# A change to a kernel

A Trainium2 kernel in raw Bass. Each change is traced through the code before it is run; then its result is given, and at the end why.

## The inputs

From the reference program:

~~~python
kernel_name = 'mk_dlrm_tower_d1_rec_r8_a25f33'
~~~

The reference program's inputs, by name, type and shape:

~~~text
dense_ctx: float32 [512, 16]
ids: int32 [512, 32]
tbl_0: float32 [125000, 64]
tbl_1: float32 [125000, 64]
tbl_2: float32 [125000, 64]
tbl_3: float32 [1250, 64]
tbl_4: float32 [1000, 64]
tbl_5: float32 [12500, 64]
tbl_6: float32 [12500, 64]
tbl_7: float32 [12500, 64]
tbl_8: float32 [1250, 64]
tbl_9: float32 [1250, 64]
tbl_10: float32 [1000, 64]
tbl_11: float32 [1250, 64]
tbl_12: float32 [1250, 64]
tbl_13: float32 [1000, 64]
tbl_14: float32 [1250, 64]
tbl_15: float32 [1250, 64]
tbl_16: float32 [1000, 64]
tbl_17: float32 [1250, 64]
tbl_18: float32 [1250, 64]
tbl_19: float32 [1000, 64]
tbl_20: float32 [1250, 64]
tbl_21: float32 [1250, 64]
tbl_22: float32 [1250, 64]
tbl_23: float32 [1250, 64]
tbl_24: float32 [1250, 64]
tbl_25: float32 [12500, 64]
tbl_26: float32 [1250, 64]
tbl_27: float32 [12500, 64]
tbl_28: float32 [12500, 64]
tbl_29: float32 [1250, 64]
tbl_30: float32 [12500, 64]
tbl_31: float32 [1250, 64]
W_top1: float32 [272, 512]
b_top1: float32 [512]
W_top2: float32 [512, 256]
b_top2: float32 [256]
W_top3: float32 [256, 1]
L0_rec_W0: float32 [128, 1024]
L0_rec_b0: float32 [128]
L0_rec_W1: float32 [128, 4096]
L0_rec_b1: float32 [128]
~~~

## The kernel

This version passes the check below. Lines that stand in the diff are not repeated here, as marked.

~~~python
import concourse.bass as bass
from concourse import mybir
from contextlib import ExitStack
import numpy as np
B = 512
M = 32
D = 64
O = 128
HALF = M // 2
SHIFTS = 4
LAST = 4
PAIRS = SHIFTS * HALF + LAST
GRAM = HALF // 2
COLS = PAIRS + GRAM + 1
VCOLS = PAIRS + 1
# ... lines 16 to 24 stand in the diff
DENSE = 16
BANK = 512
W1_PARTS = (0, 2, 8, 16, 24, 32)
def build(nc, table, ids, base, w1t, w0p, w0x, w0g, cin_b, top1, top1d, top2, top3, b_top, dense, out):
    F32, I32 = mybir.dt.float32, mybir.dt.int32
    ALU, ACT = mybir.AluOpType, mybir.ActivationFunctionType
    with ExitStack() as ctx:
        def sb(name, cols, dt=F32):
            return ctx.enter_context(nc.sbuf_tensor(name, [128, cols], dt))
        def sem(name):
            return ctx.enter_context(nc.semaphore(name))
# ... lines 36 to 45 stand in the diff
        w0p_sb = sb("w0p_sb", 4 * VCOLS)
# ... lines 47 to 56 stand in the diff
        top1_at, top1d_at = 0, 2 * TOP1
        top2_at = top1d_at + 128
        dense_at = top2_at + 4 * TOP2
        z_at = dense_at + B
        hid1, hid2 = prod[0:2], prod[2]
        psum = ctx.enter_context(nc.psum_tensor("psum", [128, 8 * BANK], F32))
        def bank(n, col=0, cols=BANK, part=0, parts=128):
            return psum[part:part + parts, n * BANK + col:n * BANK + col + cols]
        XT = 0
# ... lines 66 to 71 stand in the diff
        W_BANKS = (ACC, ACC + 1, SPARE)
        ids_in_sb = sem("ids_in_sb")
        w0p_in_sb, w0x_in_sb = sem("w0p_in_sb"), sem("w0x_in_sb")
        w1_in_sb = [sem(f"w1_in_sb{n}") for n in range(len(W1_PARTS) - 1)]
        small_in_sb = sem("small_in_sb")
        top_in_sb = sem("top_in_sb")
# ... lines 78 to 84 stand in the diff
        prod_ready = sem("prod_ready")
        fills_ready = sem("fills_ready")
        w0_ready = sem("w0_ready")
# ... lines 88 to 102 stand in the diff
        stored = sem("stored")
        W_PARTS = [(16, 17, 19, 21), (21, 22, 24, 26), (26, 28, 30, 32)]
        TOP_DMAS = 3 + 2 * TOP1 // 128
        W_ROWS = 10
        V_GROUPS = -(-VCOLS // 4)
        COPIER = [n % 3 // 2 for n in range(V_GROUPS)]
        def wait(eng, s, n):
            if n > 0:
                eng.wait_ge(s, n)
        block = ctx.enter_context(nc.Block())
        @block.sync
        def _(sp):
            sp.dma_start(at(t_sb, ids_in, [[1, idx.shape[1]]]).bitcast(I32), ids).then_inc(ids_in_sb, 16)
            sp.dma_start(at(t_sb, pair_in, [[1, 2 * 4 * VCOLS]]), w0p).then_inc(w0p_in_sb, 16)
            for n, (x0, x1) in enumerate(zip(W1_PARTS, W1_PARTS[1:])):
                sp.dma_start(w1_sb[:, x0 * O:x1 * O], w1t[:, x0 * O:x1 * O]).then_inc(w1_in_sb[n], 16)
            sp.dma_start(cin_bias[:, 0:2], cin_b).then_inc(small_in_sb, 16)
            sp.dma_start(top_bias[:, :], b_top).then_inc(small_in_sb, 16)
            sp.wait_ge(u_done, 2 * M)
            sp.dma_start(w0g_sb[:, :], w0g).then_inc(w0g_in_sb, 16)
            sp.dma_start(w1_sb[:, top1_at:top1_at + 2 * TOP1], top1).then_inc(top_in_sb, 16)
            sp.dma_start(w1_sb[:, top2_at:top2_at + 4 * TOP2], top2).then_inc(top_in_sb, 16)
            sp.dma_start(top3_sb[:, :], top3).then_inc(top_in_sb, 16)
            for j in range(TOP1 // 128):
                sp.dma_start(w1_sb[32 * j:32 * j + DENSE, top1d_at:top1d_at + 128], top1d[:, 128 * j:128 * (j + 1)])\
                    .then_inc(top_in_sb, 16)
                sp.dma_start(w1_sb[32 * j:32 * j + DENSE, dense_at:dense_at + B], dense).then_inc(top_in_sb, 16)
            sp.wait_ge(l3_ready, 2)
            row = prod[3][:, :].ap[0][0]
# ... lines 132 to 143 stand in the diff
                c = (s * TILES + 2 * t) * D
# ... lines 145 to 152 stand in the diff
                pe.wait_ge(prod_ready, 2 * u + g + 1)
            for n in range(2):
                wait(pe, t_copied[n], copied(n, 4 * u + v - 1))
            for n in range(2):
                for p in range(2):
                    j = 4 * (v % 2) + 2 * p + n
                    x, y = (SUB // 2 * g + j) * 2 * M + HALF, 4 * j * COLS
# ... lines 160 to 204 stand in the diff
            for e in range(2):
                if part in (None, e):
                    last = dve.tensor_tensor(at(p, e * COLS, [[2 * COLS, SUB], [HALF, SHIFTS], [1, HALF]]),
                                             at(x, x0, [[M, SUB], [0, SHIFTS], [1, HALF]]),
                                             at(x, x0 + SHIFTS * e, [[M, SUB], [1, SHIFTS], [1, HALF]]), ALU.mult)
            if part in (None, 2):
                last = dve.tensor_tensor(at(p, SHIFTS * HALF, [[2 * COLS, SUB], [COLS, 2], [1, LAST]]),
                                         at(x, x0, [[M, SUB], [LAST, 2], [1, LAST]]),
                                         at(x, x0 + HALF // 2, [[M, SUB], [LAST, 2], [1, LAST]]), ALU.mult)
                last.then_inc(prod_ready, 1)
            return last
        def weight_products(pe, x):
            if x in W1_PARTS:
                pe.wait_ge(w1_in_sb[W1_PARTS.index(x)], 16)
            k, y = divmod(x, HALF)
            w = w1_sb[:, x * O:(x + 1) * O]
            if x == 0:
                pe.wait_ge(w0_ready, 1)
            wait(pe, u_cross, x - 1)
            pe.matmul(bank(W_BANKS[2 * x % 3], 0, 4 * VCOLS), w, w0p_sb[:, :], start=True, stop=True)\
                .then_inc(u_done, 1)
            c = (2 * k * HALF + y) * HALF
            if x == 0:
                pe.wait_ge(w0_ready, 2)
            wait(pe, u_pairs, x)
            pe.matmul(bank(W_BANKS[(2 * x + 1) % 3], 0, HALF * HALF), w, w0x_sb[:, c:c + HALF * HALF],
                      start=True, stop=True).then_inc(u_done, 1)
        def copy_pairs(act, x):
            act.wait_ge(u_done, 2 * x + 1)
            src = at(psum, W_BANKS[2 * x % 3] * BANK, [[VCOLS, 4], [1, VCOLS]])
            act.activation(at(t_sb, coef_t_at + x, [[M, 4], [128, VCOLS]]), src, ACT.Copy).then_inc(u_pairs, 1)
        def copy_cross(dve, x):
            dve.wait_ge(u_done, 2 * x + 2)
            dve.tensor_copy(cross[:, x * HALF * HALF:(x + 1) * HALF * HALF],
                            bank(W_BANKS[(2 * x + 1) % 3], 0, HALF * HALF)).then_inc(u_cross, 1)
        XS, KS = HALF * HALF, HALF ** 3
        def add_cross(eng, e, i, k, dims, src, src_dims):
            dst = coef_t_at + i * 128 + 2 * M * e + HALF + HALF * k
            return eng.tensor_tensor(at(t_sb, dst, dims), at(t_sb, dst, dims), at(cross, src, src_dims), ALU.add)
        def fold_first(eng, shifts, step):
            for e in range(2):
                mine = [s for s in shifts if s // SHIFTS == e]
                for k in range(2 if mine else 0):
                    last = add_cross(eng, e, mine[0] % SHIFTS * HALF, k,
                                     [[HALF * 128, len(mine)], [128, HALF], [1, HALF]],
                                     k * KS + mine[0] * HALF, [[HALF, len(mine)], [XS, HALF], [1, HALF]])
            for e in range(2 if 0 in shifts else 0):
                last = add_cross(eng, e, SHIFTS * HALF, 0, [[HALF, 2], [128, LAST], [1, HALF]],
                                 LAST * e * XS + HALF // 2 * HALF, [[KS, 2], [XS, LAST], [1, HALF]])
            last.then_inc(step, 1)
        def fold_second(eng, shifts, step):
            for s in shifts:
                e, i = divmod(s, SHIFTS)
                for h, n in ((0, HALF - s), (HALF - s, s)) if s else ():
                    last = add_cross(eng, e, i * HALF + h, 0, [[HALF, 2], [128, n], [1, HALF]],
                                     (h + s) % HALF * XS + (HALF - s) * HALF, [[KS, 2], [XS, n], [1, HALF]])
            for e in range(2 if 0 in shifts else 0):
                last = add_cross(eng, e, SHIFTS * HALF, 0, [[HALF, 2], [128, LAST], [1, HALF]],
                                 (HALF // 2 + LAST * e) * XS + HALF // 2 * HALF, [[KS, 2], [XS, LAST], [1, HALF]])
            last.then_inc(step, 1)
        def transpose_coef(pe, n):
            if n < HALF and n % 4 == 0:
                pe.wait_ge(fold_step, 2 + n // 4)
            if n >= 4:
                pe.wait_ge(coef_ready[COPIER[n - 4]], COPIER[:n - 3].count(COPIER[n - 4]))
            for i in range(4 * n, min(4 * n + 4, VCOLS)):
# ... lines 271 to 309 stand in the diff
            pool.wait_ge(ident_zero, 1)
# ... lines 311 to 320 stand in the diff
                    pool.indirect_dma_start(rows[:, c:c + D], None, table[:, :],
                                            bass.IndirectOffsetOnAxis(ap=idx[:, g:g + 1], axis=0))\
                        .then_inc(gathered[s], 16)
        @block.tensor
        def _(pe):
            pe.wait_ge(ident_ready, 1)
            for n in range(10):
                pe.matmul(bank(TG, 0, 128), ident[:, :], ident[:, :], start=True, stop=True)
# ... lines 329 to 382 stand in the diff
                                     start=False, stop=(n == 1))
                    if n == 1:
                        last.then_inc(l1_done, 1)
            for j in range(TOP2 // 128):
                for n in range(TOP1 // 128):
                    if j == 0:
                        pe.wait_ge(l1_ready, n + 1)
                    c = top2_at + n * TOP2 + 128 * j
                    last = pe.matmul(bank(ACC + j), w1_sb[:, c:c + 128],
                                     hid1[n // 2][:, n % 2 * B:(n % 2 + 1) * B], start=(n == 0), stop=(n == 3))
                last.then_inc(l2_done, 1)
            for n in range(TOP2 // 128):
                pe.wait_ge(l2_ready, n + 1)
                for j in range(4):
                    c = n * B + j * B // 4
                    last = pe.matmul(bank(L3, 0, B // 4, 32 * j, 1), top3_sb[:, n:n + 1],
                                     hid2[:, c:c + B // 4], start=(n == 0), stop=(n == 1), tile_position=(0, 32 * j))
            last.then_inc(l3_done, 1)
        @block.scalar
        def _(act):
            def pairs(start, end):
                for x in range(start, end):
# ... lines 405 to 462 stand in the diff
                               bias=top_bias[:, j:j + 1]).then_inc(l1_ready, 1)
            for j in range(TOP2 // 128):
                act.wait_ge(l2_done, j + 1)
                act.activation(hid2[:, j * B:(j + 1) * B], bank(ACC + j), ACT.Relu,
                               bias=top_bias[:, 4 + j:5 + j]).then_inc(l2_ready, 1)
            act.wait_ge(l3_done, 1)
            for j in range(2):
                last = act.activation(at(prod[3], 0, [[1, B // 4]], 32 * j, 1), bank(L3, 0, B // 4, 32 * j, 1), ACT.Copy)
            last.then_inc(l3_ready, 1)
        @block.vector
        def _(dve):
            dve.wait_ge(ids_in_sb, 32)
            n = idx.shape[1]
            dve.tensor_tensor(idx[:, :], at(t_sb, ids_in, [[1, n]]).bitcast(I32),
                              at(t_sb, base_in, [[1, n]]).bitcast(I32), ALU.add).then_inc(idx_ready, 1)
            dve.wait_ge(w0p_in_sb, 16)
            n = 4 * VCOLS
            dve.tensor_tensor(w0p_sb[:, :], t_sb[:, pair_in:pair_in + n], t_sb[:, pair_in + n:pair_in + 2 * n],
                              ALU.add).then_inc(w0_ready, 1)
            dve.wait_ge(w0x_in_sb, 16)
            n = HALF * HALF
            dve.tensor_tensor(at(w0x_sb, 0, [[2 * n, 2], [n, 2], [1, n]]), at(t_sb, cross_in, [[n, 2], [0, 2], [1, n]]),
                              at(t_sb, cross_in + 2 * n, [[n, 2], [0, 2], [1, n]]), ALU.add).then_inc(w0_ready, 1)
            def cross_copies(start, end):
                for x in range(start, end):
                    copy_cross(dve, x)
            for n in range(8):
                cross_copies(n, n + 1)
                last = dve.memset(at(prod[n // 2], COLS * (1 + SUB * (n % 2)) - 1, [[COLS, SUB]]), 1.0)
            last.then_inc(fills_ready, 1)
# ... lines 493 to 513 stand in the diff
            dve.wait_ge(fold_step, 1)
            for i in range(SHIFTS):
# ... lines 516 to 533 stand in the diff
            last.then_inc(l3_ready, 1)
def _pairs():
    out = np.zeros((2, 2, PAIRS, 2), np.int64)
    for e in range(2):
        for k in range(2):
            at = [(h, (h + s) % HALF) for s in range(SHIFTS * e, SHIFTS * (e + 1)) for h in range(HALF)]
            at += [(h, h + HALF // 2) for h in range(LAST * e, LAST * (e + 1))]
            out[e, k] = np.array(at) + HALF * k
    return out.reshape(4, PAIRS, 2)
def kernel(**inputs):
    import concourse.bacc as bacc
    from concourse import mybir as _mybir
    from concourse.bass_utils import run_bass_kernel_spmd
# ... lines 547 to 553 stand in the diff
    pairs = _pairs()
    w0p = np.zeros((O, 2, 4, VCOLS), w0.dtype)
    w0p[:, 0, :, :PAIRS] = w0[:, pairs[..., 0], pairs[..., 1]]
    other = pairs[..., 0] != pairs[..., 1]
    w0p[:, 1, :, :PAIRS][:, other] = w0[:, pairs[..., 1], pairs[..., 0]][:, other]
    w0p[:, 0, 0, PAIRS] = a["L0_rec_b0"]
    lo, hi = slice(0, HALF), slice(HALF, M)
    w0x = np.stack([w0[:, lo, hi], w0[:, hi, lo], w0[:, hi, lo].transpose(0, 2, 1), w0[:, lo, hi].transpose(0, 2, 1)], axis=1)
    w0g = w0.reshape(O, M, 2, 2, GRAM).transpose(3, 2, 1, 4, 0).reshape(128, GRAM * O)
    arrays = {
        "table": np.concatenate(tables, axis=0),
        "ids": ids,
        "base": base,
        "w1t": w1.transpose(2, 1, 0).reshape(O, M * O),
        "w0p": w0p.reshape(O, -1),
        "w0x": w0x.reshape(O, -1),
        "w0g": w0g,
        "cin_b": np.stack([a["L0_rec_b0"], a["L0_rec_b1"]], axis=1),
        "top1": a["W_top1"][:2 * O].reshape(2, O, TOP1).transpose(1, 0, 2).reshape(O, -1),
        "top1d": a["W_top1"][2 * O:],
        "top2": a["W_top2"].reshape(4, 128, TOP2).transpose(1, 0, 2).reshape(128, -1),
        "top3": a["W_top3"].reshape(2, 128).T,
        "b_top": np.concatenate([a["b_top1"].reshape(4, 128), a["b_top2"].reshape(2, 128)], axis=0).T,
        "dense": a["dense_ctx"].T,
    }
    arrays = {name: np.ascontiguousarray(x) for name, x in arrays.items()}
    nc = bacc.Bacc("TRN2", target_bir_lowering=False, num_devices=1)
    args = [nc.dram_tensor(name, x.shape, _mybir.dt.from_np(x.dtype), kind="ExternalInput").ap()
            for name, x in arrays.items()]
    out = nc.dram_tensor("out", (4, B // 4), _mybir.dt.float32, kind="ExternalOutput").ap()
    build(nc, *args, out)
    r = run_bass_kernel_spmd(nc, [arrays], core_ids=[0])
    return r.results[0]["out"].reshape(B, 1)
~~~

## The check

Each version is built for the chip and then run in the instruction-level simulator with its race detector on. The run must end, and the outputs must be finite and agree with the reference within bounds. A version can fail by a data race, a semaphore race, a deadlock, NaN or inf, wrong values, a read of memory that it has not written, or a refusal by the build. The simulator fills memory that was never written with NaN and refuses most reads of bytes that still belong to an earlier tile.

## Change 1, to the kernel above

~~~diff
--- before.py
+++ after.py
@@ -16,9 +16,10 @@
 UNIT = 32
 SUB = UNIT // 2
 GROUP = 8
-UNITS = 4
-CHUNK = UNIT * UNITS
-CHUNKS = B // CHUNK
+UNITS = B // UNIT
+SLOTS = 8
+ROW_SLOTS = 4
+AHEAD = 4
 PER_GATHER = 128 // M
 TILES = UNIT // PER_GATHER
 TOP1, TOP2 = 512, 256
@@ -36,10 +37,10 @@
         def at(t, col, dims, part=0, parts=128):
             row = t[:, :].ap[0][0]
             return bass.AP(t[:, :].tensor, part * row + col, [[row, parts]] + dims)
-        t_sb = sb("t_sb", 2 * COLS * CHUNK)
+        t_sb = sb("t_sb", SLOTS * COLS * UNIT)
         coef = sb("coef", VCOLS * O)
-        coef_t_at = COLS * CHUNK
-        rows = sb("rows", UNITS * TILES * D)
+        coef_t_at = SLOTS // 2 * COLS * UNIT
+        rows = sb("rows", ROW_SLOTS * TILES * D)
         prod = [sb(f"prod{n}", SUB // 2 * 4 * COLS) for n in range(4)]
         xx = [sb(f"xx{n}", SUB * 2 * M) for n in range(2)]
         w1_sb = sb("w1_sb", M * O)
@@ -47,10 +48,12 @@
         w0x_sb = sb("w0x_sb", 2 * 2 * HALF * HALF)
         w0g_sb = w0x_sb
         ident = sb("ident", 128)
+        fold4 = sb("fold4", 3 * UNIT)
+        acc_sb = [sb(f"acc_sb{n}", 2 * O) for n in range(2)]
         cin_bias = sb("cin_bias", 4)
         top_bias = sb("top_bias", 6)
         top3_sb = sb("top3_sb", 2)
-        idx = sb("idx", UNITS * CHUNKS * TILES, I32)
+        idx = sb("idx", UNITS * TILES, I32)
         cross = coef
         pair_in, cross_in, base_in = 0, 2 * 4 * VCOLS, 2 * 4 * VCOLS + 4 * HALF * HALF
         ids_in = base_in + idx.shape[1]
@@ -66,6 +69,7 @@
         SPARE = 1
         TG = 2
         ACC = 6
+        Z = SPARE
         L1 = XT
         L3 = TG + 2
         C_BANKS = (ACC, ACC + 1, SPARE, TG)
@@ -78,7 +82,7 @@
         w0g_in_sb = sem("w0g_in_sb")
         idx_ready = sem("idx_ready")
         ident_zero, ident_ready = sem("ident_zero"), sem("ident_ready")
-        gathered = [sem(f"gathered{s}") for s in range(UNITS)]
+        gathered = [sem(f"gathered{s}") for s in range(ROW_SLOTS)]
         xt_done = sem("xt_done")
         xx_ready = sem("xx_ready")
         gram_ready = sem("gram_ready")
@@ -88,15 +92,16 @@
         bias_ready = sem("bias_ready")
         t_done = sem("t_done")
         t_copied = [sem(f"t_copied{p}") for p in range(2)]
-        cin1_done = sem("cin1_done")
-        t_free = sem("t_free")
+        cin_done = sem("cin_done")
+        acc_copied = sem("acc_copied")
+        z_done, z_copied = sem("z_done"), sem("z_copied")
+        fold4_step, fold4_ready = sem("fold4_step"), sem("fold4_ready")
         u_done = sem("u_done")
         u_pairs = sem("u_pairs")
         u_cross = sem("u_cross")
         fold_step = sem("fold_step")
         coef_tr = sem("coef_tr")
         coef_ready = [sem(f"coef_ready{n}") for n in range(2)]
-        acc_free = sem("acc_free")
         l1_done, l1_ready = sem("l1_done"), sem("l1_ready")
         l2_done, l2_ready = sem("l2_done"), sem("l2_ready")
         l3_done, l3_ready = sem("l3_done"), sem("l3_ready")
@@ -132,12 +137,12 @@
             sp.dma_start(out, bass.AP(prod[3][:, :].tensor, 0, [[32 * row, 4], [1, B // 4]])).then_inc(stored, 16)
             sp.wait_ge(stored, 16)
         def copier(group, p):
-            return int(p == 1 and group % 2 == 1 and group // 4 != UNITS - 1)
+            return int(p == 1 and group % 2 == 1 and group // 4 != AHEAD - 1)
         def copied(n, groups):
             return sum(copier(i, p) == n for i in range(groups) for p in range(2))
-        def transpose_rows(pe, q, s):
-            u = UNITS * q + s
-            pe.wait_ge(gathered[s], (q + 1) * 16 * TILES)
+        def transpose_rows(pe, u):
+            s = u % ROW_SLOTS
+            pe.wait_ge(gathered[s], (u // ROW_SLOTS + 1) * 16 * TILES)
             wait(pe, xx_ready, 2 * u)
             wait(pe, gram_ready, 2 * u)
             for t in range(TILES // 2):
@@ -145,8 +150,7 @@
                 last = pe.matmul(bank(XT, 128 * t, 128), rows[:, c:c + 2 * D], ident[:, :],
                                  is_transpose=True, start=True, stop=True)
             last.then_inc(xt_done, 1)
-        def t_group(pe, q, s, v):
-            u = UNITS * q + s
+        def t_group(pe, u, v):
             g = v // 2
             if v % 2 == 0:
                 pe.wait_ge(gram_ready, 2 * u + g + 1)
@@ -160,45 +164,44 @@
                     for k in range(2):
                         for r in range(2):
                             last = pe.matmul(bank(TG + 2 * (v % 2) + r, 2 * n * COLS, 2 * COLS, 32 * (2 * p + k), M),
-                                             xx[s % 2][D * r:D * (r + 1), x:x + M],
-                                             prod[2 * (s % 2) + g][D * r:D * (r + 1),
+                                             xx[u % 2][D * r:D * (r + 1), x:x + M],
+                                             prod[2 * (u % 2) + g][D * r:D * (r + 1),
                                                                    y + 2 * k * COLS:y + 2 * (k + 1) * COLS],
                                              start=True, stop=True)
             last.then_inc(t_done, 1)
-        def copy_t(eng, copy, n, q, t_at, s, v):
-            u = UNITS * q + s
+        def t_at(u):
+            return u % SLOTS * COLS * UNIT
+        def copy_t(eng, copy, n, u, v):
             for p in range(2):
                 if copier(4 * u + v, p) != n:
                     continue
-                if s == 0:
-                    wait(eng, t_free, q)
+                if SLOTS // 2 <= u < SLOTS:
+                    eng.wait_ge(coef_tr, V_GROUPS)
+                wait(eng, cin_done, u - SLOTS + 1)
                 eng.wait_ge(t_done, 4 * u + v + 1)
                 for e in range(2):
                     src = at(psum, (TG + 2 * (v % 2)) * BANK + e * COLS, [[1, COLS], [BANK, 2], [2 * COLS, 2]], D * p, D)
-                    dst = at(t_sb, t_at + s * UNIT + v * GROUP + 4 * p, [[CHUNK, COLS], [2, 2], [1, 2]], D * e, D)
+                    dst = at(t_sb, t_at(u) + v * GROUP + 4 * p, [[UNIT, COLS], [2, 2], [1, 2]], D * e, D)
                     last = copy(dst, src)
                 last.then_inc(t_copied[n], 1)
-        def act_copy_t(act, q, t_at, s, v):
-            copy_t(act, lambda o, i: act.activation(o, i, ACT.Copy), 0, q, t_at, s, v)
-        def dve_copy_t(dve, q, t_at, s, v):
-            copy_t(dve, dve.tensor_copy, 1, q, t_at, s, v)
-        def act_xx(act, q, s, g):
-            u = UNITS * q + s
+        def act_copy_t(act, u, v):
+            copy_t(act, lambda o, i: act.activation(o, i, ACT.Copy), 0, u, v)
+        def dve_copy_t(dve, u, v):
+            copy_t(dve, dve.tensor_copy, 1, u, v)
+        def act_xx(act, u, g):
             act.wait_ge(xt_done, u + 1)
             wait(act, t_done, 4 * (u - 1))
             src = at(psum, XT * BANK + g * SUB // 2 * M, [[HALF, SUB], [0, 2], [1, HALF]])
-            dst = at(xx[s % 2], g * SUB // 2 * 2 * M, [[M, SUB], [HALF, 2], [1, HALF]])
+            dst = at(xx[u % 2], g * SUB // 2 * 2 * M, [[M, SUB], [HALF, 2], [1, HALF]])
             act.activation(dst, src, ACT.Copy).then_inc(xx_ready, 1)
-        def act_gram(act, q, s, g):
-            u = UNITS * q + s
+        def act_gram(act, u, g):
             act.wait_ge(xt_done, u + 1)
             wait(act, t_done, 4 * (u - 2) + 2 * (g + 1))
             src = at(psum, XT * BANK + g * SUB // 2 * M, [[HALF, SUB], [GRAM, 2], [1, GRAM]])
-            dst = at(prod[2 * (s % 2) + g], PAIRS, [[2 * COLS, SUB], [COLS, 2], [1, GRAM]])
+            dst = at(prod[2 * (u % 2) + g], PAIRS, [[2 * COLS, SUB], [COLS, 2], [1, GRAM]])
             act.activation(dst, src, ACT.Copy).then_inc(gram_ready, 1)
-        def products(dve, q, s, g, part=None):
-            u = UNITS * q + s
-            p, x, x0 = prod[2 * (s % 2) + g], xx[s % 2], g * SUB // 2 * 2 * M
+        def products(dve, u, g, part=None):
+            p, x, x0 = prod[2 * (u % 2) + g], xx[u % 2], g * SUB // 2 * 2 * M
             if part in (None, 0):
                 dve.wait_ge(xx_ready, 2 * u + g + 1)
                 wait(dve, t_done, 4 * (u - 2) + 2 * (g + 1))
@@ -271,39 +274,59 @@
                 c = coef_t_at + i * 128
                 last = pe.matmul(bank(C_BANKS[n % 4], (i - 4 * n) * 128, 128), t_sb[:, c:c + 128],
                                  ident[:, :], is_transpose=True, start=True, stop=True)
-            last.then_inc(coef_tr if n < V_GROUPS - 1 else t_free, 1)
+            last.then_inc(coef_tr, 1)
         def copy_coef(eng, copy, n):
             if n == COPIER.index(COPIER[n]):
                 eng.wait_ge(fold_step, 1 + SHIFTS)
             c = min(4, VCOLS - 4 * n) * O
-            if n < V_GROUPS - 1:
-                eng.wait_ge(coef_tr, n + 1)
-            else:
-                eng.wait_ge(t_free, 1)
+            eng.wait_ge(coef_tr, n + 1)
             copy(coef[:, 4 * n * O:4 * n * O + c], bank(C_BANKS[n % 4], 0, c)).then_inc(coef_ready[COPIER[n]], 1)
-        CIN = [(ACC + 1, w0g_sb, i * O, (PAIRS + i) * CHUNK, i == 0, i == GRAM - 1) for i in range(GRAM)]
-        CIN += [(ACC, coef, i * O, (i if i < PAIRS else COLS - 1) * CHUNK, i == 0, i == VCOLS - 1) for i in range(VCOLS)]
-        def cin(pe, c, t_at, part):
+        STEPS = UNITS - AHEAD
+        PARTS = 4 * (UNITS - 1) // STEPS
+        def acc(u):
+            return (ACC + u % 2) * BANK
+        def cin_part(pe, u, part):
             if part == 0:
                 for n in range(2):
-                    pe.wait_ge(t_copied[n], copied(n, (c + 1) * UNITS * 4))
-                wait(pe, acc_free, 2 * c)
+                    pe.wait_ge(t_copied[n], copied(n, 4 * (u + 1)))
+                wait(pe, acc_copied, u - 1)
                 for n in range(2):
                     pe.wait_ge(coef_ready[n], COPIER.count(n))
-            for n, w, wc, tc, first, end in CIN[len(CIN) * part // 4:len(CIN) * (part + 1) // 4]:
-                last = pe.matmul(bank(n, 0, CHUNK), w[:, wc:wc + O], t_sb[:, t_at + tc:t_at + tc + CHUNK],
-                                 start=first, stop=end)
-                if end:
-                    last.then_inc(cin1_done if n == ACC + 1 else t_free, 1)
-        def copy_z(act, q):
-            for n, done in ((1, cin1_done), (0, t_free)):
-                act.wait_ge(done, q + 2 - n)
-                act.activation(at(w1_sb, z_at + (1 - n) * B + q * CHUNK, [[1, CHUNK]]), bank(ACC + n, 0, CHUNK),
-                               ACT.Identity, bias=cin_bias[:, 3 - n:4 - n]).then_inc(acc_free, 1)
-        def chunk(step, q, final=False):
-            for s in range(UNITS):
-                step(q, s, [(q, s + n) if s + n < UNITS else (None if final else (q + 1, s + n - UNITS))
-                            for n in range(3)])
+                for i in range(GRAM):
+                    cin_tile(pe, u, i % 4, 0, PAIRS + i, w0g_sb[:, i * O:(i + 1) * O], i < 4, i >= GRAM - 4)
+            for i in range(VCOLS * part // 4, VCOLS * (part + 1) // 4):
+                last = cin_tile(pe, u, i % 4, 1, i if i < PAIRS else COLS - 1, coef[:, i * O:(i + 1) * O],
+                                i < 4, i >= VCOLS - 4)
+            if part == 3:
+                last.then_inc(cin_done, 1)
+        def cin_tile(pe, u, j, n, col, w, start, stop):
+            c = t_at(u) + col * UNIT
+            return pe.matmul(at(psum, acc(u) + n * O, [[1, O]], UNIT * j, UNIT), t_sb[:, c:c + UNIT], w,
+                             start=start, stop=stop, tile_position=(0, UNIT * j))
+        def copy_acc(eng, copy, u):
+            eng.wait_ge(cin_done, u + 1)
+            wait(eng, z_done, u - 1)
+            copy(acc_sb[u % 2][:, :], at(psum, acc(u), [[1, 2 * O]])).then_inc(acc_copied, 1)
+        def fold_z(pe, u):
+            pe.wait_ge(acc_copied, u + 1)
+            if u == 0:
+                pe.wait_ge(fold4_ready, 1)
+            wait(pe, z_copied, u - 1)
+            for n in range(2):
+                last = pe.matmul(bank(Z, (2 * (u % 2) + n) * UNIT, UNIT), acc_sb[u % 2][:, n * O:(n + 1) * O],
+                                 fold4[:, 0:UNIT], start=True, stop=True)
+            last.then_inc(z_done, 1)
+        def copy_z(act, u):
+            act.wait_ge(z_done, u + 1)
+            for n in range(2):
+                last = act.activation(at(w1_sb, z_at + n * B + u * UNIT, [[1, UNIT]]),
+                                      bank(Z, (2 * (u % 2) + n) * UNIT, UNIT),
+                                      ACT.Identity, bias=cin_bias[:, 2 + n:3 + n])
+            last.then_inc(z_copied, 1)
+        def ends(u):
+            return range(max(0, PARTS * (u - AHEAD) // 4), PARTS * (u - AHEAD + 1) // 4)
+        def late(u):
+            return u >= UNITS - 4
         @block.gpsimd
         def _(pool):
             pool.memset(ident[:, :], 0.0).then_inc(ident_zero, 1)
@@ -311,10 +334,10 @@
             pool.affine_select(out=ident[:, :], in_=ident[:, :], compare_op=ALU.not_equal, fill=1.0, base=0,
                                pattern=[[-1, 128]], channel_multiplier=1).then_inc(ident_ready, 1)
             pool.wait_ge(idx_ready, 1)
-            for u in range(CHUNKS * UNITS):
-                s = u % UNITS
-                if u >= UNITS:
-                    pool.wait_ge(xt_done, u - UNITS + 1)
+            for u in range(UNITS):
+                s = u % ROW_SLOTS
+                if u >= ROW_SLOTS:
+                    pool.wait_ge(xt_done, u - ROW_SLOTS + 1)
                 for n in range(TILES):
                     c = (s * TILES + n) * D
                     g = u * TILES + n
@@ -329,54 +352,72 @@
             def weights(start, end):
                 for x in range(start, end):
                     weight_products(pe, x)
+            def l1_dense(pe, j):
+                pe.matmul(bank(L1 + j), w1_sb[32 * j:32 * j + DENSE, top1d_at:top1d_at + 128],
+                          w1_sb[32 * j:32 * j + DENSE, dense_at:dense_at + B], start=True, stop=False)
             weights(0, W_ROWS)
-            transpose_rows(pe, 0, 0)
+            transpose_rows(pe, 0)
             weights(W_ROWS, W_PARTS[0][0])
-            transpose_rows(pe, 0, 1)
+            transpose_rows(pe, 1)
             pe.wait_ge(fills_ready, 1)
-            for s, (x0, x1, x2, x3) in enumerate(W_PARTS):
-                t_group(pe, 0, s, 0)
-                t_group(pe, 0, s, 1)
+            for u, (x0, x1, x2, x3) in enumerate(W_PARTS):
+                t_group(pe, u, 0)
+                t_group(pe, u, 1)
                 weights(x0, x1)
-                t_group(pe, 0, s, 2)
+                t_group(pe, u, 2)
                 weights(x1, x2)
-                t_group(pe, 0, s, 3)
+                t_group(pe, u, 3)
                 weights(x2, x3)
-                transpose_rows(pe, (s + 2) // UNITS, (s + 2) % UNITS)
+                transpose_rows(pe, u + 2)
             for v in range(4):
-                t_group(pe, 0, 3, v)
+                t_group(pe, AHEAD - 1, v)
             pe.wait_ge(u_pairs, M)
             pe.wait_ge(u_cross, M)
             for n in range(V_GROUPS):
                 if n == C_BANKS.index(TG):
                     for p in range(2):
-                        pe.wait_ge(t_copied[p], copied(p, UNITS * 4 - 1))
+                        pe.wait_ge(t_copied[p], copied(p, AHEAD * 4 - 1))
                 transpose_coef(pe, n)
                 if n == V_GROUPS - 4:
-                    transpose_rows(pe, 1, 1)
+                    transpose_rows(pe, AHEAD + 1)
             n = max(n for n in range(V_GROUPS) if C_BANKS[n % 4] == TG)
             pe.wait_ge(coef_ready[COPIER[n]], COPIER[:n + 1].count(COPIER[n]))
             pe.wait_ge(w0g_in_sb, 16)
-            def step(q, s, ahead, last_at):
-                for v in range(4):
-                    t_group(pe, q, s, v)
-                if ahead[2]:
-                    transpose_rows(pe, *ahead[2])
-                cin(pe, q - 1, last_at, s)
-            for c in range(1, CHUNKS):
-                chunk(lambda q, s, ahead: step(q, s, ahead, (q - 1) % 2 * COLS * CHUNK), c, final=c == CHUNKS - 1)
+            def parts(start, end):
+                for n in range(start, end):
+                    cin_part(pe, n // 4, n % 4)
+                    if n % 4 == 3 and n > 4:
+                        fold_z(pe, n // 4 - 1)
+            for u in range(AHEAD, UNITS):
+                p = PARTS * (u - AHEAD)
+                t_group(pe, u, 0)
+                t_group(pe, u, 1)
+                parts(p, p + 2)
+                t_group(pe, u, 2)
+                t_group(pe, u, 3)
+                if u + 2 < UNITS and not late(u + 2):
+                    transpose_rows(pe, u + 2)
+                if u + 1 < UNITS and late(u + 1):
+                    transpose_rows(pe, u + 1)
+                parts(p + 2, p + PARTS)
+            last_u = UNITS - 1
             pe.wait_ge(top_in_sb, TOP_DMAS * 16)
-            pe.wait_ge(xx_ready, 2 * CHUNKS * UNITS)
-            pe.wait_ge(gram_ready, 2 * CHUNKS * UNITS)
+            pe.wait_ge(xx_ready, 2 * UNITS)
+            pe.wait_ge(gram_ready, 2 * UNITS)
             for n in range(2):
-                pe.wait_ge(t_copied[n], copied(n, CHUNKS * UNITS * 4 - 1))
+                pe.wait_ge(t_copied[n], copied(n, UNITS * 4 - 1))
+            cin_part(pe, last_u, 0)
+            cin_part(pe, last_u, 1)
+            fold_z(pe, last_u - 1)
+            cin_part(pe, last_u, 2)
+            cin_part(pe, last_u, 3)
             for j in range(TOP1 // 128):
-                pe.matmul(bank(L1 + j), w1_sb[32 * j:32 * j + DENSE, top1d_at:top1d_at + 128],
-                          w1_sb[32 * j:32 * j + DENSE, dense_at:dense_at + B], start=True, stop=False)
-            for part in range(4):
-                cin(pe, c, c % 2 * COLS * CHUNK, part)
+                if j != Z - L1:
+                    l1_dense(pe, j)
+            fold_z(pe, last_u)
+            pe.wait_ge(z_copied, UNITS)
+            l1_dense(pe, Z - L1)
             for n in range(2):
-                pe.wait_ge(acc_free, 2 * CHUNKS - 1 + n)
                 for j in range(TOP1 // 128):
                     c = top1_at + n * TOP1 + 128 * j
                     last = pe.matmul(bank(L1 + j), w1_sb[:, c:c + 128], w1_sb[:, z_at + n * B:z_at + (n + 1) * B],
@@ -405,58 +446,63 @@
                     copy_pairs(act, x)
             act.dma_start(at(t_sb, base_in, [[1, idx.shape[1]]]).bitcast(I32), base).then_inc(ids_in_sb, 16)
             act.dma_start(at(t_sb, cross_in, [[1, 4 * HALF * HALF]]), w0x).then_inc(w0x_in_sb, 16)
-            def rows_pieces(q, s):
-                return [(f, q, s, g) for f in (act_xx, act_gram) for g in range(2)]
+            def rows_pieces(u):
+                return [(f, u, g) for f in (act_xx, act_gram) for g in range(2)]
             def piece(pieces, n):
-                for f, q, s, g in pieces[:n]:
-                    f(act, q, s, g)
+                for f, u, g in pieces[:n]:
+                    f(act, u, g)
                 del pieces[:n]
             pairs(0, W_ROWS)
-            pieces = rows_pieces(0, 0)
+            pieces = rows_pieces(0)
             piece(pieces, 2)
             for x in range(W_ROWS, W_PARTS[0][0]):
                 pairs(x, x + 1)
                 piece(pieces, 1)
-            for s, (x0, x1, x2, x3) in enumerate(W_PARTS):
-                pieces = rows_pieces(0, s + 1)
+            for u, (x0, x1, x2, x3) in enumerate(W_PARTS):
+                pieces = rows_pieces(u + 1)
                 piece(pieces, 2)
-                act_copy_t(act, 0, 0, s, 0)
+                act_copy_t(act, u, 0)
                 piece(pieces, 1)
-                act_copy_t(act, 0, 0, s, 1)
+                act_copy_t(act, u, 1)
                 for x in range(x0, x3):
                     if x == x1:
-                        act_copy_t(act, 0, 0, s, 2)
+                        act_copy_t(act, u, 2)
                     if x == x2:
-                        act_copy_t(act, 0, 0, s, 3)
+                        act_copy_t(act, u, 3)
                     pairs(x, x + 1)
                     piece(pieces, 1)
             for v in range(4):
-                act_copy_t(act, 0, 0, 3, v)
+                act_copy_t(act, AHEAD - 1, v)
                 if v == 1:
-                    act_xx(act, 1, 0, 0)
-            pieces = rows_pieces(1, 0)[1:]
+                    act_xx(act, AHEAD, 0)
+            pieces = rows_pieces(AHEAD)[1:]
             for n in range(V_GROUPS):
                 if COPIER[n] == 0:
                     copy_coef(act, lambda o, i: act.activation(o, i, ACT.Copy), n)
                     piece(pieces, 1)
             for g in range(2):
-                act_xx(act, 1, 1, g)
-            def step(q, s, ahead, t_at):
-                for g in range(2):
-                    act_copy_t(act, q, t_at, s, 2 * g)
-                    act_copy_t(act, q, t_at, s, 2 * g + 1)
-                    if ahead[1]:
-                        act_gram(act, *ahead[1], g)
-                if ahead[2]:
-                    act_xx(act, *ahead[2], 0)
-                    act_xx(act, *ahead[2], 1)
-                if s == UNITS - 1:
-                    copy_z(act, q - 1)
+                act_xx(act, AHEAD + 1, g)
             act.wait_ge(bias_ready, 1)
             act.wait_ge(u_done, 2 * M)
-            for c in range(1, CHUNKS):
-                chunk(lambda q, s, ahead: step(q, s, ahead, q % 2 * COLS * CHUNK), c, final=c == CHUNKS - 1)
-            copy_z(act, c)
+            for u in range(AHEAD, UNITS):
+                for g in range(2):
+                    act_copy_t(act, u, 2 * g)
+                    act_copy_t(act, u, 2 * g + 1)
+                    if u + 1 < UNITS and not late(u + 1):
+                        act_gram(act, u + 1, g)
+                    for x in ends(u - 1) if g == 0 else ():
+                        if x > 0:
+                            copy_z(act, x - 1)
+                if u + 2 < UNITS and not late(u + 2):
+                    act_xx(act, u + 2, 0)
+                    act_xx(act, u + 2, 1)
+                if u + 1 < UNITS and late(u + 1):
+                    for g in range(2):
+                        act_xx(act, u + 1, g)
+                        act_gram(act, u + 1, g)
+            for x in range(UNITS - 3, UNITS - 1):
+                copy_z(act, x)
+            copy_z(act, UNITS - 1)
             for j in range(TOP1 // 128):
                 act.wait_ge(l1_done, j + 1)
                 act.activation(hid1[j // 2][:, j % 2 * B:(j % 2 + 1) * B], bank(L1 + j), ACT.Relu,
@@ -493,21 +539,21 @@
             dve.wait_ge(fills_ready, 1)
             cross_copies(8, W_ROWS)
             for n in range(6):
-                products(dve, 0, 0, n // 3, n % 3)
+                products(dve, 0, n // 3, n % 3)
                 cross_copies(W_ROWS + n, W_ROWS + n + 1)
-            for s, (x0, x1, x2, x3) in enumerate(W_PARTS):
-                products(dve, 0, s + 1, 0, 0)
-                dve_copy_t(dve, 0, 0, s, 1)
+            for u, (x0, x1, x2, x3) in enumerate(W_PARTS):
+                products(dve, u + 1, 0, 0)
+                dve_copy_t(dve, u, 1)
                 cross_copies(x0, x1)
-                products(dve, 0, s + 1, 0, 1)
+                products(dve, u + 1, 0, 1)
                 cross_copies(x1, x2)
-                products(dve, 0, s + 1, 0, 2)
-                products(dve, 0, s + 1, 1, 0)
-                dve_copy_t(dve, 0, 0, s, 3)
+                products(dve, u + 1, 0, 2)
+                products(dve, u + 1, 1, 0)
+                dve_copy_t(dve, u, 3)
                 cross_copies(x2, x2 + 1)
-                products(dve, 0, s + 1, 1, 1)
+                products(dve, u + 1, 1, 1)
                 cross_copies(x2 + 1, x3)
-                products(dve, 0, s + 1, 1, 2)
+                products(dve, u + 1, 1, 2)
             dve.wait_ge(u_pairs, M)
             dve.wait_ge(u_cross, M)
             fold_first(dve, range(2 * SHIFTS), fold_step)
@@ -516,18 +562,29 @@
                 fold_second(dve, (i, SHIFTS + i), fold_step)
             copies = [n for n in range(V_GROUPS) if COPIER[n] == 1]
             for n in range(6):
-                products(dve, 1, 0, n // 3, n % 3)
+                products(dve, AHEAD, n // 3, n % 3)
                 for m in copies[n:n + 1]:
                     copy_coef(dve, dve.tensor_copy, m)
-            def step(q, s, ahead, t_at):
-                for g in range(2):
-                    dve_copy_t(dve, q, t_at, s, 2 * g + 1)
-                    if ahead[1]:
-                        products(dve, *ahead[1], g)
+            dve.wait_ge(ident_ready, 1)
+            dve.tensor_tensor(at(fold4, UNIT, [[UNIT, 2], [1, UNIT]]), at(ident, 0, [[UNIT, 2], [1, UNIT]]),
+                              at(ident, 2 * UNIT, [[UNIT, 2], [1, UNIT]]), ALU.add).then_inc(fold4_step, 1)
+            dve.wait_ge(fold4_step, 1)
+            dve.tensor_tensor(fold4[:, 0:UNIT], fold4[:, UNIT:2 * UNIT], fold4[:, 2 * UNIT:3 * UNIT], ALU.add)\
+                .then_inc(fold4_ready, 1)
             dve.wait_ge(small_in_sb, 32)
             dve.tensor_scalar(cin_bias[:, 2:4], cin_bias[:, 0:2], float(D), None, ALU.mult).then_inc(bias_ready, 1)
-            for c in range(1, CHUNKS):
-                chunk(lambda q, s, ahead: step(q, s, ahead, q % 2 * COLS * CHUNK), c, final=c == CHUNKS - 1)
+            for u in range(AHEAD, UNITS):
+                for g in range(2):
+                    dve_copy_t(dve, u, 2 * g + 1)
+                    if u + 1 < UNITS and not late(u + 1):
+                        products(dve, u + 1, g)
+                    for x in ends(u - 1) if g == 0 else ():
+                        copy_acc(dve, dve.tensor_copy, x)
+                if u + 1 < UNITS and late(u + 1):
+                    for g in range(2):
+                        products(dve, u + 1, g)
+            copy_acc(dve, dve.tensor_copy, UNITS - 2)
+            copy_acc(dve, dve.tensor_copy, UNITS - 1)
             dve.wait_ge(l3_done, 1)
             for j in range(2, 4):
                 last = dve.tensor_copy(at(prod[3], 0, [[1, B // 4]], 32 * j, 1), bank(L3, 0, B // 4, 32 * j, 1))
@@ -547,7 +604,7 @@
     a = {name: np.asarray(x) for name, x in inputs.items()}
     tables = [a[f"tbl_{f}"] for f in range(M)]
     starts = np.cumsum([0] + [t.shape[0] for t in tables])[:-1].astype(np.int32)
-    ids = a["ids"].reshape(CHUNKS * UNITS, TILES // 2, 2, 2, 2, M).transpose(2, 4, 5, 0, 1, 3).reshape(128, -1)
+    ids = a["ids"].reshape(UNITS, TILES // 2, 2, 2, 2, M).transpose(2, 4, 5, 0, 1, 3).reshape(128, -1)
     base = np.ascontiguousarray(np.broadcast_to(np.tile(starts, PER_GATHER)[:, None], ids.shape))
     w0 = a["L0_rec_W0"].reshape(O, M, M)
     w1 = a["L0_rec_W1"].reshape(O, M, O)
~~~

### Trace

1. Hunks in order, no judgement.
- Constants: UNITS=16, SLOTS=8, ROW_SLOTS=4, AHEAD=4.
- Buffers: `t_sb` is re-laid per unit; `fold4` and `acc_sb` are new; `Z = SPARE` (bank 1).
- Semaphores: `cin1_done`, `t_free`, `acc_free` go. `cin_done`, `acc_copied`, `z_done`, `z_copied`, `fold4_step`, `fold4_ready` arrive.
- Helpers: unit index `u` replaces (q, s). `copy_t` gets new slot waits, and the last coefficient transpose now increments `coef_tr`.
- `cin` becomes `cin_part`, `copy_acc`, `fold_z`, `copy_z`; `ends` and `late` are new.
- Pool gathers, the PE loop, the ACT loop, the DVE loop and the host `ids` reshape follow the new indices.

2. Space. Bytes per partition: t_sb 8·77·32·4 = 78848, coef 35328, rows 8192, prod 39424, xx 8192, w1_sb 16384, w0p_sb 1104, w0x_sb 4096, ident 512, fold4 384, acc_sb 2048, small tiles and idx 560. The sum is 195072. The Trainium skill's SBUF page gives about 208 KiB usable, 212992. It fits.

3. Do slots 4 to 7 overwrite coefficients still in use? `coef_t_at` = 9856 and the coefficients span 69·128 = 8832 columns, ending at 18688. Units 4 to 7 write from column 9856 on and wait `coef_tr` at V_GROUPS = 18. All 18 transposes now increment it, including the last. For u = 8, `wait(eng, cin_done, u - SLOTS + 1)` asks for 1, so unit 0 is consumed; for u = 15 it asks for 8. Closed.

4. Staging at columns 0 onward lies in slot 0, which unit 0 writes. PE passes `w0_ready` at 1 and 2 before `t_group(pe, 0, 0)`, and gathers wait `idx_ready`. `copy_t` then waits `t_done`, so the staging reads have ended. Closed.

5. Accumulation in one bank. `cin_tile` writes acc columns 0–127 for n=0 and 128–255 for n=1, at partitions 32j. The n=1 start clears the written-bits of the same bank and quadrant. The gram tiles (i = 0..7) are complete by then and get no further addition, and their data stays. For n=1, starts are i=0..3 and stops i=65..68, one of each per quadrant. Parts split at 0, 17, 34, 51, 69. Shapes are 128×32 stationary and 128×128 moving, giving 32×128. Column tiles in disjoint quadrants may share a bank, per the Trainium skill's PSUM page. Closed.

6. Fold matrix. The first add gives ident[c] + ident[c+64] for c = 0..63; after `fold4_step` the second gives a one where p % 32 equals the column. `fold_z` yields [O, 32 items], the sum over four quadrants. Gram goes to z_at with bias column 2, the coefficient part to z_at+B with column 3, the same pairing as the removed code. Values are sound when each unit is copied.

7. Z bank. `fold_z(u)` writes half u%2 of bank 1 and waits `z_copied` ≥ u-1, so `copy_z(u-1)` may still be reading the other half. Is it ordered otherwise? At loop u=6, n=11 triggers `fold_z(1)`, after `t_group(6,1)` and before `transpose_rows`. ACT issues `copy_z(0)` after copying groups 0 and 1 of unit 6. Neither `acc_copied` ≥ 2 (from DVE) nor `z_copied` ≥ 0 orders the two. Both touch bank 1 on the same quadrants. The skill's PSUM page says collision goes by bank and quadrant, not by address. This is open as a possible conflict. In time, part 11 begins 18 matmuls before the fold and part 10 another 17, so ACT may well be finished. It is schedule dependent.

8. Part counts. STEPS = 12 and PARTS = 4·15//12 = 5. PE runs n = 5(u-4) to 5(u-4)+4.
- u=4: n=0..4, finishing unit 0.
- u=7: n=15..19, finishing units 3 and 4.
- u=14: n=50..54, finishing unit 12 at n=51.
- u=15: n=55..59, finishing unit 13 at n=55 and unit 14 at n=59.

Unit 15 follows after the loop.

9. Does DVE copy each unit? `ends(u)` is range(5(u-4)//4, 5(u-3)//4): ends(4)={0}, ends(5)={1}, ends(6)={2}, ends(7)={3,4}, ends(8)={5}, ends(9)={6}, ends(10)={7}, ends(11)={8,9}, ends(12)={10}, ends(13)={11}, ends(14)={12}, ends(15)={13,14}. DVE walks `for x in ends(u - 1)` up to u=15, so it reaches ends(14)={12}. That is 13 copies, 0..12. Then come `copy_acc(..., UNITS - 2)` = 14 and `copy_acc(..., UNITS - 1)` = 15. No call has x=13. In total `acc_copied` can reach only 15.

10. ACT likewise: `copy_z(act, x - 1)` for x=1..12 gives 0..11. The tail `range(UNITS - 3, UNITS - 1)` gives 13, 14, then 15. Index 12 is absent, so `z_copied` totals at most 15 against `pe.wait_ge(z_copied, UNITS)` = 16.

11. Following the tail with numbers.
- n=55: cin_done=14; `fold_z(12)` needs acc_copied ≥ 13 and z_copied ≥ 11, both met; z_done=13.
- n=56: `cin_part(14, 0)` needs acc_copied ≥ 13, met. n=59: cin_done=15.
- DVE `copy_acc(14)` needs cin_done ≥ 15 and z_done ≥ 13, met; acc_copied=14.
- `fold_z(13)` needs acc_copied ≥ 14 and z_copied ≥ 12, met by the wrong copy. It reads acc_sb[1], which still holds unit 11; z_done=14.
- `cin_part(15, 0)` needs acc_copied ≥ 14, met, and writes over unit 13's accumulator. Part 1 follows.
- `fold_z(14)` needs acc_copied ≥ 15. The only remaining increment is `copy_acc(15)`, which waits cin_done ≥ 16.
- cin_done reaches 16 only in `cin_part(pe, last_u, 3)`, behind `fold_z(last_u - 1)` on PE.

PE and DVE wait on each other. ACT reaches `copy_z(14)` and waits z_done ≥ 15, never met. Queue timing cannot change these counts.

12. Remaining: `late` starts at u=12. In iteration 11 transposes of unit 13 are skipped and unit 12 is issued by the second test; unit 12 is not issued in iteration 10 because `late(12)` holds. ACT and DVE use the same tests, so each unit is handled once. Gathers wait `xt_done` ≥ u-3. These close.

13. Forecast ranking. The missing copy of unit 13 makes the stall certain on every schedule, at `fold_z(14)`. The shared Z bank is a possible conflict earlier in the run, depending on overlap or on how strictly unordered same-bank accesses are judged. Wrong values for unit 13 would never reach the output. A hang is the expected first result.

Verdict before the run: it deadlocks (chance of passing: 3 in 100).

### Result

The version failed with a data race.

~~~text
PsumBankConflict: PSUM bank conflict (core 0): PE WRITE(psum) and the earlier Activation READ(psum) both use PSUM bank 1, partitions 0-31, and nothing orders them: the earlier instruction is Activation instruction #161 and engine PE is only synchronized with Activation instructions through #151.
Prior Instruction I-3774 : ACT Activation out=[dt.float32@w1_sb_set+3200:[[4096, 128], [1, 32]]] in=[dt.float32@psum_set+544:[[4096, 128], [1, 32]], dt.float32@cin_bias_set+3:[[4, 128], [1, 1]], 1, 0] func=ActivationFunctionType.Identity  update:S[z_copied]++1
Current Instruction I-1512 :  PE Matmult wait:S[acc_copied]>=2 out=[dt.float32@psum_set+576:[[4096, 128], [1, 32]]] in=[dt.float32@fold4_set:[[96, 128], [1, 32]], dt.float32@acc_sb1_set:[[256, 128], [1, 128]]] start_tensor_calc=True stop_tensor_calc=True tile_size=(128, 128) tile_position=(0, 0) 
~~~

## Trying a fix

Step 7 found it: `copy_z(0)` reads bank 1 at 544 while `fold_z(1)` (`acc_copied` 2) writes 576, and `wait(pe, z_copied, u - 1)` orders nothing. The folds also move later: `fold_z(3)` already precedes `copy_acc(3)`'s `t_group(8, 1)`. Steps 9 and 10 name other omissions.

~~~diff
--- before.py
+++ after.py
@@ -312,5 +312,5 @@
             if u == 0:
                 pe.wait_ge(fold4_ready, 1)
-            wait(pe, z_copied, u - 1)
+            wait(pe, z_copied, u)
             for n in range(2):
                 last = pe.matmul(bank(Z, (2 * (u % 2) + n) * UNIT, UNIT), acc_sb[u % 2][:, n * O:(n + 1) * O],
@@ -387,6 +387,6 @@
                 for n in range(start, end):
                     cin_part(pe, n // 4, n % 4)
-                    if n % 4 == 3 and n > 4:
-                        fold_z(pe, n // 4 - 1)
+                    if n % 4 == 0 and n > 4:
+                        fold_z(pe, n // 4 - 2)
             for u in range(AHEAD, UNITS):
                 p = PARTS * (u - AHEAD)
@@ -408,4 +408,5 @@
                 pe.wait_ge(t_copied[n], copied(n, UNITS * 4 - 1))
             cin_part(pe, last_u, 0)
+            fold_z(pe, last_u - 2)
             cin_part(pe, last_u, 1)
             fold_z(pe, last_u - 1)
@@ -501,5 +502,5 @@
                         act_xx(act, u + 1, g)
                         act_gram(act, u + 1, g)
-            for x in range(UNITS - 3, UNITS - 1):
+            for x in range(UNITS - 4, UNITS - 1):
                 copy_z(act, x)
             copy_z(act, UNITS - 1)
@@ -584,4 +585,5 @@
                     for g in range(2):
                         products(dve, u + 1, g)
+            copy_acc(dve, dve.tensor_copy, UNITS - 3)
             copy_acc(dve, dve.tensor_copy, UNITS - 2)
             copy_acc(dve, dve.tensor_copy, UNITS - 1)
~~~

Each fold now waits for every earlier `copy_z`. Folds 3 and 8 move to n=20 and n=40, behind the `t_group` calls that release their copies. Fold 13 follows `cin_part(15, 0)`; the tails supply `copy_acc(13)` and `copy_z(12)`, so both counts reach 16. The stricter wait risks a new cycle, but the counts for every unit close. No space is added. What remains is a fault later than the first run reached. Chance of passing: 85 in 100.

The patched version passed the check.

The pass confirms that the five hunks together order the bank and leave no stall; no hunk was run alone, and the patched version was not run on a chip. The patch cures the fault. `fold_z(u)` can no longer overlap `copy_z(u - 1)`, so alternating halves of bank 1 serves no purpose. `fold_z(pe, n // 4 - 2)` moves each fold in the loop one part later, although only folds 3 and 8 stood ahead of the `t_group` calls that release their copies, and they did so under the old wait too.

## Why change 1 failed

Two engines that touch one PSUM bank and quadrant must be ordered, whatever the columns, as the Trainium skill's PSUM page states. Before the change `wait(pe, acc_free, 2 * c)` held PE until ACT had read both accumulator banks.

A chip would be at risk too: that page measures overlapping accesses at disjoint columns as a collision error with wrong reads. Whether these two overlap in time is not run.

The trace in hindsight. Steps 7, 11 and 13 went wrong, and step 13 ranked the hang first. Step 7 had the exact pair but left it open as "schedule dependent" because ACT "may well be finished". The check asks whether a semaphore orders the pair; the matmul count in step 7 orders nothing. The absent wait at u=1 was therefore a failure in itself.

The missing copies of steps 9 and 10 recount correctly, but steps 11 and 13 put the stall too late. Step 8 lists n=19 in iteration 7, and there `fold_z(3)` waits `acc_copied` ≥ 4. By step 9, ends(7)={3,4} is walked by DVE in iteration 8, after `dve_copy_t(dve, 8, 1)`, which needs a `t_group` that PE issues after the fold. So PE and DVE would stop there, before any tail count matters. Neither hang was run, since the race stopped the version first. In the patched version fold 3 comes at n=20, and the tails copy units 13 and 12.

To carry over. When a PSUM result is double-buffered by columns inside one bank, check that the producer waits for another engine's previous read of the same bank and quadrant, not only for the reader of its own columns. Rank such an unordered pair by where it stands in the program, ahead of a certain hang that comes later. Then check, iteration by iteration, that each wait's increment does not stand behind work the waiting engine issues later.
